# A change to a kernel

A Trainium2 kernel in raw Bass. Each change is traced through the code before it is run; then its result is given, and at the end why.

## The inputs

From the reference program:

~~~python
kernel_name = 'mk_adj_ffn_d1_adj_256_57b0e8'
~~~

The reference program's inputs, by name, type and shape:

~~~text
x: float32 [128, 128, 256]
adj: float32 [128, 128, 128]
L0_gnn_W: float32 [256, 256]
L0_gnn_a: float32 [512, 1]
L0_ffn_Wr: float32 [256, 8]
L0_ffn_br: float32 [8]
L0_ffn_W1: float32 [8, 256, 256]
L0_ffn_b1: float32 [8, 256]
L0_ffn_g1: float32 [8, 256]
L0_ffn_be1: float32 [8, 256]
L0_ffn_m1: float32 [8, 256]
L0_ffn_v1: float32 [8, 256]
L0_ffn_W2: float32 [8, 256, 256]
L0_ffn_b2: float32 [8, 256]
L0_ffn_g2: float32 [8, 256]
L0_ffn_be2: float32 [8, 256]
L0_ffn_m2: float32 [8, 256]
L0_ffn_v2: float32 [8, 256]
L0_ffn_Wo: float32 [8, 256, 256]
L0_ffn_bo: float32 [8, 256]
~~~

## The kernel

This version passes the check below. Parts that the changes do not touch are left out, as marked.

~~~python
from contextlib import ExitStack
import concourse.bass as bass
from concourse import mybir
F32 = mybir.dt.float32
F32R = mybir.dt.float32r
ALU = mybir.AluOpType
ACT = mybir.ActivationFunctionType
AX_X = mybir.AxisListType.X
P = 128
LN_EPS = 1e-5
ADJ_EPS = 1e-6
BN_EPS = 1e-3
SLOPE = 0.2
def wait(eng, sem, value):
    if isinstance(value, int) and value <= 0:
        return
    eng.wait_ge(sem, value)
def adj_ffn(nc, x, adj, gnn_w, gnn_a, wr, br, w1, b1, g1, be1, m1, v1, w2, b2, g2, be2, m2, v2, wo, bo, out):
    B, N, D = x.shape
    E = wr.shape[1]
    C = D // P
    GB = 4
    T = GB * N
    G = B // GB
    HB = GB // 2
    EC = E * C
    H = T // 2
    Q = 7
# ... lines 29 to 32 left out
    x1_dram = nc.dram_tensor("x1_scratch", (G, P, GB * D), F32, kind="Internal").ap()
    with ExitStack() as ctx:
        def sb(name, shape, dt=F32, stack=ctx):
            return stack.enter_context(nc.sbuf_tensor(name, shape, dt))
        def sem(name, stack=ctx):
            return stack.enter_context(nc.semaphore(name))
# ... lines 39 to 46 left out
        w_stage = sb("w_stage", [P, Q + 1, P])
        w_half = [w_stage[:, 2 * C * i:2 * C * (i + 1), :].rearrange("p q n -> p (q n)") for i in range(2)]
        bn_cols = sb("bn_cols", [P, 4, EC])
        last_st = sb("last_st", [P, GB, 6])
# ... lines 51 to 66 left out
        ps_wide = ctx.enter_context(nc.psum_tensor("ps_wide", [P, 2 * C, T], F32))
# ... lines 68 to 75 left out
        x1_loaded = sem("x1_loaded")
        xn_ready = sem("xn_ready")
        xT_ready = sem("xT_ready")
        xs_copied = sem("xs_copied")
        xs_sum = sem("xs_sum")
        xqhi_done = sem("xqhi_done")
        xqlo_done = sem("xqlo_done")
        X_GROUPS = ((0, 3), (3, 5), (5, 7))
        B11, T1, B21, T2, T4, T3, B22, B12 = range(Q + 1)
        def load_x1(sp, t):
            wait(sp, xT_ready, t)
            sp.dma_start(x1t[:, :, :].rearrange("p b d -> p (b d)"), x1_dram[t]).then_inc(x1_loaded, 16)
        def tile_normalise(dve, t):
            dve.wait_ge(x1_loaded, 16 * (t + 1))
            for b4 in range(GB):
                last = nc.vector.tensor_scalar(x1t[:, b4, :], x1t[:, b4, :], mean_all[:, t, b4:b4 + 1],
                                               rstd_all[:, t, b4:b4 + 1], ALU.subtract, ALU.mult)
            last.then_inc(xn_ready, 1)
        def tile_transpose(pe, t, ps_x):
            pe.wait_ge(xn_ready, t + 1)
            for c in range(C):
                for b4 in range(GB):
                    last = nc.tensor.transpose(ps_x[:, c, b4 * N:(b4 + 1) * N], x1t[:, b4, c * P:(c + 1) * P],
                                               ident[:, :])
            last.then_inc(xT_ready, 1)
        def tile_copy(act, t, ps_x):
            act.wait_ge(xT_ready, t + 1)
            wait(act, xqlo_done, 3 * t)
            for c, (first, step) in enumerate(((B11, B12 - B11), (B21, B22 - B21))):
                last = nc.scalar.activation(xs[:, first:first + step + 1:step, :],
                                            ps_x[:, c, :].rearrange("p (t n) -> p t n", n=H), ACT.Copy)
            last.then_inc(xs_copied, 1)
        def tile_sums(pool, t):
            pool.wait_ge(xs_copied, t + 1)
            nc.gpsimd.tensor_tensor(xs[:, T1, :], xs[:, B12, :], xs[:, B11, :], ALU.subtract).then_inc(xs_sum, 1)
            nc.gpsimd.tensor_tensor(xs[:, T3, :], xs[:, B22, :], xs[:, B12, :], ALU.subtract).then_inc(xs_sum, 1)
# ... lines 112 to 114 left out
            nc.gpsimd.tensor_tensor(xs[:, T4, :], xs[:, B21, :], xs[:, T2, :], ALU.subtract).then_inc(xs_sum, 1)
        def tile_high(act, t, group):
            act.wait_ge(xs_sum, 4 * (t + 1))
            q = slice(*X_GROUPS[group])
            nc.scalar.activation(xq_hi[:, q, :], xs[:, q, :], ACT.Copy).then_inc(xqhi_done, 1)
        def tile_low(dve, t, group):
            dve.wait_ge(xqhi_done, 3 * t + group + 1)
            q = slice(*X_GROUPS[group])
            nc.vector.tensor_tensor(xq_lo[:, q, :], xs[:, q, :], xq_hi[:, q, :].bitcast(F32),
                                    ALU.subtract).then_inc(xqlo_done, 1)
        def product(acc_ps, i, src_hi, src_lo, m, start, stop):
            cols = slice(m * P, (m + 1) * P)
# ... lines 127 to 138 left out
        with ExitStack() as sa:
            def sba(name, shape, dt=F32):
                return sb(name, shape, dt, sa)
            def ps(name, shape):
                return sa.enter_context(nc.psum_tensor(name, shape, F32))
# ... lines 144 to 175 left out
            ve2 = sba("ve2", [P, GB])
            x1s_low = sba("x1s_low", [P, HB, D])
            x1s_high = sba("x1s_high", [P, HB, D])
            ps_th = ps("ps_th", [P, GB * D])
            ps_xT = ps_th[:, :].rearrange("p (c t) -> p c t", c=C)
# ... lines 181 to 236 left out
            N_SMALL = 2 * 5 + 3
# ... lines 238 to 241 left out
            def ago(g, n):
                q = g[1] - n
                return (g[0] + q // 2, q % 2)
            def exists(g):
                return not isinstance(g[0], int) or 0 <= num(g) < G
            def over_groups(eng, step):
                for i in range(-2, 2 * K0):
                    step((i // 2, i % 2), 0)
# ... lines 250 to 255 left out
            def is_step(g, n):
                return isinstance(g[0], int) and num(g) == n
            BN_STEP = 0
# ... lines 259 to 263 left out
            def _(sp):
                def load_x(g):
                    p = g[1]
                    wait(sp, xn_done, num(g) - 1)
                    sp.dma_start(x_sb[p][:, :, :], x_g[num(g)]).then_inc(x_loaded[p], 16)
                load_x((0, 0))
                sp.dma_start(gw[:, :, 0:D], gnn_w.rearrange("(c p) n -> p c n", p=P)).then_inc(proj_loaded, 16)
                sp.dma_start(a_rows[:, :], gnn_a.rearrange("(r p) o -> r (p o)", p=P)).then_inc(proj_loaded, 16)
                load_x((0, 1))
                for layer, rows in enumerate(((g1, b1, be1, m1, v1), (g2, b2, be2, m2, v2))):
                    for i, r in enumerate(rows):
                        sp.dma_start(bn_rows[:, layer, i, :],
                                     r.rearrange("e (c p) -> (e c) p", p=P)).then_inc(small_loaded, 16)
                sp.dma_start(wr_sb[:, :, :], wr.rearrange("(c p) e -> p c e", p=P)).then_inc(small_loaded, 16)
                sp.dma_start(br_sb[:, :], br.partition_broadcast(P)).then_inc(small_loaded, 16)
                sp.dma_start(bo_sb[:, :], bo).then_inc(small_loaded, 16)
                def step(g, layer):
                    p = g[1]
                    if exists(ago(g, -2)):
                        load_x(ago(g, -2))
                    b = ago(g, 3)
                    if exists(b):
                        wait(sp, x1_done, num(b) + 1)
                        sp.dma_start(x1_dram[num(b)], x1[b[1]][:, :, :].rearrange("p b d -> p (b d)")
                                     ).then_inc(x1_stored[b[1]], 16)
                    r = ago(g, 1)
                    if exists(r):
                        wait(sp, x1_done, num(r) - 1)
                        sp.dma_start(res[r[1]][:, :, :], x_g[num(r)]).then_inc(res_loaded[r[1]], 16)
                    if exists(g):
                        wait(sp, p_done, num(g) - 1)
                        sp.dma_start(adj_sb[p][:, :, :], adj_g[num(g)]).then_inc(adj_loaded[p], 16)
                    if layer == 1 and p == 0:
                        e = g[0] - K0
                        sp.wait_ge(wq_done, e + 1)
                        w1_halves = w1[e].rearrange("(c p) (m n) -> c p m n", p=P, n=P)
                        sp.dma_start(w_stage[:, 0:Q + 1:Q, :], w1_halves[0]).then_inc(w_loaded, 16)
                        sp.dma_start(w_stage[:, 2:5:2, :], w1_halves[1]).then_inc(w_loaded, 16)
                    if layer == 2:
                        i = second(g)
                        sp.wait_ge(wq_done, E + 1)
                        sp.wait_ge(w_done, i + 1)
                        sp.dma_start(w_half[p].rearrange("p (c n) -> p c n", c=C),
                                     w2[i].rearrange("(c p) n -> p c n", p=P)).then_inc(w2_loaded[p], 16)
                    if is_step(g, 2 * K0 - 1):
                        sp.wait_ge(x1_stored[0], 16)
                        load_x1(sp, 0)
                for i in range(2 * K0):
                    step((i // 2, i % 2), 0)
                for layer, (low, high) in ((1, (K0, K1)), (2, (K1, K2))):
                    with sp.Fori(low, high) as k:
                        step((k, 0), layer)
                        step((k, 1), layer)
                for i in range(2 * K2, G + 3):
                    step((i // 2, i % 2), 0)
# ... lines 319 to 420 left out
            def _(act):
# ... lines 422 to 435 left out
                def step(g, layer):
                    p = g[1]
                    b = ago(g, 2)
                    if exists(b):
                        act.wait_ge(pT_ready, num(b) + 1)
                        wait(act, h_ready, num(b))
                        nc.scalar.activation(pT[:, :, :], ps_pT[:, :, :], ACT.Copy).then_inc(pT_copied, 1)
                    t = ago(g, 4)
                    if exists(t):
                        act.wait_ge(rstd2_done, num(t) + 1)
                        wait(act, acc_low_done, num(t))
                        for b4 in range(HB):
                            last = nc.scalar.activation(x1s_low[:, b4, :], x1[t[1]][:, b4, :], ACT.Copy,
                                                        scale=rstd_all[:, num(t), b4:b4 + 1])
                        last.then_inc(x1s_low_done, 1)
                    nxt = ago(g, -1)
                    if exists(nxt):
                        normalise(nxt)
                    a = ago(g, 1)
                    if exists(a):
                        r = a[1]
                        act.wait_ge(bias_done, num(a) + 1)
                        wait(act, e_max_done, num(a))
                        for b4 in range(GB):
                            nc.scalar.activation(e_sb[:, 0, b4, :], ps_s[:, b4, :], ACT.Exp,
                                                 bias=exp_bias[r][:, 0, b4:b4 + 1])
                            last = nc.scalar.activation(e_sb[:, 1, b4, :], ps_s[:, b4, :], ACT.Exp,
                                                        bias=exp_bias[r][:, 1, b4:b4 + 1], scale=SLOPE)
                        last.then_inc(e_done, 1)
                    if is_step(g, BN_STEP - 1):
                        act.wait_ge(bn_T, 1)
                        nc.scalar.activation(bn_in[:, :, :, :].rearrange("p l i k -> p (l i) k"), ps_bn,
                                             ACT.Copy).then_inc(bn_copied, 1)
                    if is_step(g, G):
                        tile_copy(act, 0, ps_x0)
                    if layer == 1 and p == 1:
                        e = g[0] - K0
                        act.wait_ge(wq_sum, 4 * (e + 1))
                        nc.scalar.activation(wq_hi[:, e, :, :], w_stage[:, 0:Q, :], ACT.Copy).then_inc(wq_hi_done, 1)
                    if layer == 2:
                        i = second(g)
                        act.wait_ge(w2_loaded[p], 16 * (g[0] - K1 + 1))
                        nc.scalar.activation(w_hi[:, i, :, :].rearrange("p c n -> p (c n)"),
                                             w_half[p], ACT.Copy).then_inc(w_hi_done, 1)
                    if exists(g):
                        act.wait_ge(wh_ready, num(g) + 1)
                        wait(act, h_ready, num(g) - 1)
                        nc.scalar.activation(wh[p][:, :, :], ps_wide[:, :, 0:D + 2], ACT.Copy).then_inc(wh_copied, 1)
                    if exists(nxt):
                        act.wait_ge(xnT_ready, num(nxt) + 1)
                        wait(act, wh_ready, num(nxt))
                        nc.scalar.activation(xnT[:, :, :], ps_xT, ACT.Copy).then_inc(xnT_copied, 1)
                over_groups(act, step)
                for group in range(3):
                    tile_high(act, 0, group)
            @block.vector
            def _(dve):
# ... lines 493 to 514 left out
                def step(g, layer):
# ... lines 516 to 519 left out
                    def stats_part(b4):
                        if exists(nxt):
                            stats_1(nxt, b4)
# ... lines 523 to 542 left out
                        stats_part(3)
                    else:
                        for b4 in range(GB):
                            stats_part(b4)
                    if is_step(g, G - 1):
                        dve.wait_ge(rstd2_done, 1)
                        tile_normalise(dve, 0)
                    b = ago(g, 2)
                    q = b[1]
                    t = ago(g, 3)
                    if exists(nxt):
                        dve.wait_ge(bnst1, num(nxt) + 1)
                    elif exists(b):
# ... lines 556 to 566 left out
                    if exists(b):
# ... lines 568 to 573 left out
                        for b4 in range(GB):
                            if b4 == HB:
                                dve.wait_ge(h_ready, num(b) + 1)
                            last = nc.vector.scalar_tensor_tensor(out=x1[q][:, b4, :], in0=ps_h[:, b4, :],
                                                                  scalar=rinv[:, b4:b4 + 1], in1=res[q][:, b4, :],
                                                                  op0=ALU.mult, op1=ALU.add)
                            if b4 == HB - 1:
                                last.then_inc(x1_low_done, 1)
                        last.then_inc(x1_done, 1)
                    with_stats = exists(b) and not is_step(b, G - 1)
                    if exists(a):
                        dve.wait_ge(e_done, num(a) + 1)
# ... lines 586 to 604 left out
                for group in range(3):
                    tile_low(dve, 0, group)
                dve.wait_ge(x1_done, G)
                for b4 in range(GB):
# ... lines 609 to 619 left out
            def _(pe):
# ... lines 621 to 632 left out
                last.then_inc(va_ready, 1)
                def project(g, graphs):
                    for b4 in graphs:
                        for c in range(C):
                            mm = nc.tensor.matmul(ps_wide[:, b4, 0:D + 2], xnT[:, c, b4 * N:(b4 + 1) * N],
                                                  gw[:, c, :], start=(c == 0), stop=(c == C - 1))
                    return mm
                def step(g, layer):
# ... lines 641 to 657 left out
                    if is_step(g, G):
                        pe.wait_ge(wh_copied, G)
                        tile_transpose(pe, 0, ps_x0)
                    if is_step(g, 0):
                        pe.wait_ge(va_copied, 1)
# ... lines 663 to 666 left out
                    if exists(b):
                        pe.wait_ge(pT_copied, num(b) + 1)
                        pe.wait_ge(wh_copied, num(b) + 1)
                        wait(pe, x1_done, num(b))
                        pe.wait_ge(xnT_copied, min(num(g) + 1, G) if isinstance(g[0], int) else num(g) + 1)
                        for b4 in range(GB):
                            last = nc.tensor.matmul(ps_h[:, b4, :], pT[:, b4, :], wh[b[1]][:, b4, 0:D], start=True,
                                                    stop=True)
                            if b4 == HB - 1:
                                last.then_inc(h_low_ready, 1)
                        last.then_inc(h_ready, 1)
# ... lines 678 to 695 left out
        with ExitStack() as sbk:
            def sbb(name, shape, dt=F32):
                return sb(name, shape, dt, sbk)
            def psb(name, shape):
                return sbk.enter_context(nc.psum_tensor(name, shape, F32))
# ... lines 701 to 724 left out
            ps_t = psb("ps_t", [P, C * T])
            ps_t_x = ps_t[:, :].rearrange("p (c n) -> p c n", c=C)
            def semb(name):
                return sem(name, sbk)
            w3_loaded = [semb(f"w3_loaded{i}") for i in range(2)]
            w3_hi_done = semb("w3_hi_done")
            w3_done = semb("w3_done")
            last_ve_done = semb("last_ve_done")
            last_rstd_done = semb("last_rstd_done")
            mean_rstd_done = semb("mean_rstd_done")
            feat_sum_done = semb("feat_sum_done")
            feat_done = semb("feat_done")
            featT_ready = semb("featT_ready")
# ... lines 738 to 745 left out
            w_rows_ready = semb("w_rows_ready")
            w_bc_done = semb("w_bc_done")
            w_nodeT_ready = semb("w_nodeT_ready")
            w_nodeT_copied = semb("w_nodeT_copied")
            bias_ready = semb("bias_ready")
            bias_out_done = semb("bias_out_done")
            p1_done = semb("p1_done")
            p2_done = semb("p2_done")
            p4_done = semb("p4_done")
            p7_done = semb("p7_done")
            p3_done = semb("p3_done")
            v1_done = semb("v1_done")
            v2_done = semb("v2_done")
            v3_done = semb("v3_done")
# ... lines 760 to 766 left out
            hi2_done = semb("hi2_done")
            lo2_done = semb("lo2_done")
            l3_done = semb("l3_done")
            res_loaded_b = semb("res_loaded_b")
            resb_done = semb("resb_done")
            out_done = semb("out_done")
            out_stored = semb("out_stored")
            UNITS = E * G
            LEAD = 3
            def unit(t, n):
                return (t + n // E, n % E)
            def uno(u):
                return E * u[0] + u[1]
            def exists_unit(u):
                return not isinstance(u[0], int) or 0 <= uno(u) < UNITS
            def over_tiles(eng, step):
                for n in range(LEAD + 1):
                    step(0, n)
                for n in range(LEAD + 1, LEAD + 1 + E):
                    step(0, n)
                with eng.Fori(1, G - 1) as t:
                    for n in range(LEAD + 1, LEAD + 1 + E):
                        step(t, n)
                for n in range(LEAD + 1, LEAD + 1 + E):
                    step(G - 1, n)
            def starts(u, n):
                return isinstance(u[0], int) and uno(u) == n
            block = sbk.enter_context(nc.Block())
            @block.sync
            def _(sp):
                for p in range(2):
                    sp.wait_ge(x1_stored[p], 16 * (G // 2))
                def body(t, last):
                    if not last:
                        load_x1(sp, t + 1)
                    if isinstance(t, int) and t == 0:
                        for e in range(E):
                            wait(sp, w3_done, e - 1)
                            sp.dma_start(w_half[e % 2].rearrange("p (c n) -> p c n", c=C),
                                         wo[e].rearrange("(c p) n -> p c n", p=P)).then_inc(w3_loaded[e % 2], 16)
                        sp.wait_ge(feat_sum_done, 1)
                    wait(sp, out_stored, 16 * t)
                    sp.dma_start(resb[:, :, :].rearrange("p b d -> p (b d)"), x1_dram[t]).then_inc(res_loaded_b, 16)
                    sp.wait_ge(out_done, 2 * (t + 1))
                    sp.dma_start(out_g[t], resb[:, :, :]).then_inc(out_stored, 16)
                body(0, False)
                with sp.Fori(1, G - 1) as t:
                    body(t, False)
                body(G - 1, True)
                sp.wait_ge(out_stored, 16 * G)
            @block.gpsimd
            def _(pool):
                p = (G - 1) % 2
                pool.wait_ge(last_stats_done, 1)
                nc.gpsimd.tensor_tensor(last_ve[:, :], last_mv[:, :, 1], eps_cols[:, :], ALU.add).then_inc(last_ve_done, 1)
                nc.gpsimd.tensor_tensor(mean_all[:, G - 1, :], last_mv[:, :, 0], ones_cols[:, :], ALU.mult)
                pool.wait_ge(last_ve_done, 1)
                nc.gpsimd.tensor_tensor(rstd_all[:, G - 1, :], last_ve[:, :], minus_half[:, 0:GB],
                                        ALU.pow).then_inc(last_rstd_done, 1)
                pool.wait_ge(last_rstd_done, 1)
                nc.gpsimd.tensor_tensor(mean_rstd[:, :, :], mean_all[:, :, :], rstd_all[:, :, :],
                                        ALU.mult).then_inc(mean_rstd_done, 1)
                for e in range(E):
                    pool.wait_ge(w3_hi_done, e + 1)
                    nc.gpsimd.tensor_tensor(wo_lo[:, e, :, :].rearrange("p c n -> p (c n)"), w_half[e % 2],
                                            wo_hi[:, e, :, :].rearrange("p c n -> p (c n)").bitcast(F32),
                                            ALU.subtract).then_inc(w3_done, 1)
                pool.wait_ge(bias_out_done, 1)
                def body(t, last):
                    pool.wait_ge(res_loaded_b, 16 * (t + 1))
                    nc.gpsimd.tensor_tensor(resb[:, :, :], resb[:, :, :],
                                            bias_out[:, None, :].to_broadcast([P, GB, D]),
                                            ALU.add).then_inc(resb_done, 1)
                    if not last:
                        tile_sums(pool, t + 1)
                body(0, False)
                with pool.Fori(1, G - 1) as t:
                    body(t, False)
                body(G - 1, True)
            @block.scalar
            def _(act):
                def high_1(u):
                    act.wait_ge(z1_done, uno(u) + 1)
                    act.wait_ge(z2_done, uno(u) + 1)
                    wait(act, l2_done, C * uno(u))
                    nc.scalar.activation(h1_hi[:, :, :], z[:, :, :], ACT.Relu).then_inc(hi1_done, 1)
                def copy_sum(u, slot, m, done):
                    cols = slice(C * u[1] + m, C * u[1] + m + 1)
                    nc.scalar.activation(v[:, slot, :], ps_l1[:, 0, 0:H], ACT.Identity, bias=bn_cols[:, 1, cols],
                                         scale=bn_cols[:, 0, cols]).then_inc(done, 1)
                def relu_2(u, m):
                    act.wait_ge(l2_done, C * uno(u) + m + 1)
                    if m == 0:
                        wait(act, lo2_done, uno(u))
                    cols = slice(C * u[1] + m, C * u[1] + m + 1)
                    nc.scalar.activation(h2[:, m, :], ps_l2[:, m, :], ACT.Relu, bias=bn_cols[:, 3, cols],
                                         scale=bn_cols[:, 2, cols]).then_inc(r2_done, 1)
                def high_2(u):
                    act.wait_ge(m2_done, uno(u) + 1)
                    wait(act, l3_done, 2 * (uno(u) - 1))
                    nc.scalar.activation(h2_hi[u[1] % 2][:, :, :], h2w[:, :, :], ACT.Copy).then_inc(hi2_done, 1)
                def step(t, n):
                    new, prev, old = unit(t, n), unit(t, n - 1), unit(t, n - 2)
                    if exists_unit(prev):
                        high_1(prev)
                    if starts(new, 2):
                        act.wait_ge(featT_ready, 1)
                        nc.scalar.activation(featT[:, :, :], ps_t[:, 0:D].rearrange("p (c n) -> p c n", c=C),
                                             ACT.Copy, scale=1.0 / B).then_inc(featT_copied, 1)
                    if exists_unit(new):
                        act.wait_ge(p1_done, uno(new) + 1)
                        wait(act, z1_done, uno(new))
                        copy_sum(new, 0, 0, v1_done)
                    if exists_unit(old):
                        relu_2(old, 1)
                    if new[1] == E - 1 and exists_unit(unit(t, n + 1)):
                        act.wait_ge(p2_done, uno(new) + 1)
                        tile_high(act, unit(t, n + 1)[0], 0)
                    if exists_unit(new):
                        act.wait_ge(p4_done, uno(new) + 1)
                        copy_sum(new, 1, 0, v2_done)
                    if starts(new, 2):
                        act.wait_ge(neg_max_done, 1)
                        nc.scalar.activation(e_w[:, :], logits[:, :], ACT.Exp, bias=neg_max[:, :]).then_inc(e_w_done, 1)
                        act.wait_ge(w_rows_ready, 1)
                        nc.scalar.activation(w_bc[:, :, :], ps_y[:, :, :].rearrange("p b (e n) -> p (b e) n", n=P),
                                             ACT.Copy).then_inc(w_bc_done, 1)
                        act.wait_ge(w_nodeT_ready, 1)
                        nc.scalar.activation(w_nodeT[:, :], ps_t[0:E, 0:P], ACT.Copy).then_inc(w_nodeT_copied, 1)
                    if exists_unit(old):
                        high_2(old)
                    if new[1] == E - 1 and exists_unit(unit(t, n + 1)):
                        tile_high(act, unit(t, n + 1)[0], 1)
                    if exists_unit(new):
                        act.wait_ge(p7_done, uno(new) + 1)
                        wait(act, z2_done, uno(new))
                        copy_sum(new, 2, 1, v3_done)
                    if starts(new, 2):
                        act.wait_ge(bias_ready, 1)
                        nc.scalar.activation(bias_out[:, :], ps_t[:, T:T + D], ACT.Copy).then_inc(bias_out_done, 1)
                    if exists_unit(prev):
                        relu_2(prev, 0)
                    if new[1] == E - 2 and exists_unit(unit(t, n + 2)):
                        tile_copy(act, unit(t, n + 2)[0], ps_t_x)
                    if new[1] == E - 1 and exists_unit(unit(t, n + 1)):
                        act.wait_ge(p3_done, uno(new) + 1)
                        tile_high(act, unit(t, n + 1)[0], 2)
                    if isinstance(new[0], int) and uno(new) < E // 2:
                        for e in range(2 * uno(new), 2 * uno(new) + 2):
                            act.wait_ge(w3_loaded[e % 2], 16 * (e // 2 + 1))
                            nc.scalar.activation(wo_hi[:, e, :, :].rearrange("p c n -> p (c n)"), w_half[e % 2],
                                                 ACT.Copy).then_inc(w3_hi_done, 1)
                over_tiles(act, step)
            @block.vector
            def _(dve):
                def sum_2(u):
                    e = u[1]
                    dve.wait_ge(v3_done, uno(u) + 1)
                    wait(dve, lo1_done, uno(u))
                    nc.vector.scalar_tensor_tensor(out=z[:, 1, :].rearrange("p (t n) -> p t n", n=H),
                                                   in0=ps_l1[:, :, H:T], scalar=bn_cols[:, 0, C * e + 1:C * e + 2],
                                                   in1=v[:, 2:3, :].to_broadcast([P, 2, H]), op0=ALU.mult,
                                                   op1=ALU.add).then_inc(z2_done, 1)
                def sum_1(u):
                    e = u[1]
                    dve.wait_ge(p3_done, uno(u) + 1)
                    dve.wait_ge(v2_done, uno(u) + 1)
                    nc.vector.scalar_tensor_tensor(out=z[:, 0, :], in0=ps_l1[:, 1, :],
                                                   scalar=bn_cols[:, 0, C * e:C * e + 1],
                                                   in1=v[:, 0:2, :].rearrange("p t n -> p (t n)"), op0=ALU.mult,
                                                   op1=ALU.add).then_inc(z1_done, 1)
                def low_1(u):
                    dve.wait_ge(hi1_done, uno(u) + 1)
                    nc.vector.scalar_tensor_tensor(out=h1_lo[:, :, :], in0=z[:, :, :], scalar=0.0,
                                                   in1=h1_hi[:, :, :].bitcast(F32), op0=ALU.max,
                                                   op1=ALU.subtract).then_inc(lo1_done, 1)
                def gate_2(u):
                    e = u[1]
                    dve.wait_ge(r2_done, C * (uno(u) + 1))
                    nc.vector.tensor_tensor(h2w[:, :, :].rearrange("p c (b n) -> p (c b) n", n=N),
                                            h2[:, :, :].rearrange("p c (b n) -> p (c b) n", n=N),
                                            w_bc[:, e:e + 1, :].to_broadcast([P, C * GB, N]),
                                            ALU.mult).then_inc(m2_done, 1)
                def low_2(u):
                    p = u[1] % 2
                    dve.wait_ge(hi2_done, uno(u) + 1)
                    nc.vector.tensor_tensor(h2_lo[p][:, :, :], h2w[:, :, :], h2_hi[p][:, :, :].bitcast(F32),
                                            ALU.subtract).then_inc(lo2_done, 1)
                def out_add(t, half):
                    g = slice(half * HB, (half + 1) * HB)
                    dve.wait_ge(l3_done, 2 * E * t + 2 * E - 1 + half)
                    dve.wait_ge(resb_done, t + 1)
                    nc.vector.tensor_tensor(resb[:, g, :], ps_y[:, g, :], resb[:, g, :],
                                            ALU.add).then_inc(out_done, 1)
                def feature_mean():
                    dve.wait_ge(acc_done, 1)
                    dve.wait_ge(last_rstd_done, 1)
                    add_group(G - 1)
                    dve.wait_ge(mean_rstd_done, 1)
                    nc.vector.reduce_sum(mean_sum[:, :], mean_rstd[:, :, :].rearrange("p g b -> p (g b)"), AX_X)
                    dve.wait_ge(acc_done, 2)
                    nc.vector.tensor_reduce(feat_sum[:, :], acc[:, :, :].rearrange("p b d -> p d b"), AX_X,
                                            ALU.add).then_inc(feat_sum_done, 1)
                    dve.wait_ge(feat_sum_done, 1)
                    nc.vector.tensor_scalar(feat[:, :], feat_sum[:, :], mean_sum[:, :], None,
                                            ALU.subtract).then_inc(feat_done, 1)
                def gate_softmax():
# ... lines 974 to 977 left out
                    nc.vector.tensor_reduce(neg_max[:, :], logits[:, :], AX_X, ALU.max,
                                            negate=True).then_inc(neg_max_done, 1)
                    dve.wait_ge(e_w_done, 1)
                    nc.vector.reduce_sum(e_sum[:, :], e_w[:, :], AX_X).then_inc(e_sum_done, 1)
# ... lines 982 to 984 left out
                    nc.vector.tensor_scalar(w_node[:, :], e_w[:, :], e_rinv[:, :], None,
                                            ALU.mult).then_inc(w_node_done, 1)
                def step(t, n):
                    new, prev, old = unit(t, n), unit(t, n - 1), unit(t, n - 2)
                    done = unit(t, n - LEAD)
                    if exists_unit(prev):
                        low_1(prev)
                    if starts(new, 1):
                        feature_mean()
                    if starts(new, 2):
                        gate_softmax()
                        dve.wait_ge(w_bc_done, 1)
                    if exists_unit(old):
                        gate_2(old)
                    if new[1] == E - 1 and exists_unit(unit(t, n + 1)):
                        tile_low(dve, unit(t, n + 1)[0], 0)
                    if done[1] == E - 1 and exists_unit(done):
                        out_add(done[0], 0)
                        out_add(done[0], 1)
                    if exists_unit(new):
                        sum_2(new)
                    if exists_unit(old):
                        low_2(old)
                    if new[1] == E - 1 and exists_unit(unit(t, n + 1)):
                        tile_low(dve, unit(t, n + 1)[0], 1)
                    if exists_unit(new):
                        sum_1(new)
                    if new[1] == E - 1 and exists_unit(unit(t, n + 1)):
                        tile_low(dve, unit(t, n + 1)[0], 2)
                    if new[1] == E - 4 and exists_unit(unit(t, n + 4)):
                        tile_normalise(dve, unit(t, n + 4)[0])
                over_tiles(dve, step)
            @block.tensor
            def _(pe):
                def strassen(out_ps, e, q, start, stop):
                    terms = ((wq_hi, xq_hi), (wq_lo, xq_hi), (wq_hi, xq_lo))
                    for n, (w, x) in enumerate(terms):
                        mm = nc.tensor.matmul(out_ps, w[:, e, q, :], x[:, q, :], start=start and n == 0,
                                              stop=stop and n == len(terms) - 1, skip_group_check=True)
                    return mm
                a_sum, a_p4 = ps_l1[:, 0, 0:H], ps_l1[:, 0, H:T]
                x_p2, x_p5 = ps_l1[:, 1, 0:H], ps_l1[:, 1, H:T]
                def layer_2(u, m):
                    product(ps_l2[:, m, :], u[1], h1_hi, h1_lo, m, True, True).then_inc(l2_done, 1)
                def layer_3(u, half):
                    e = u[1]
                    hi, lo = h2_hi[e % 2], h2_lo[e % 2]
                    per_bank = T // D
                    for b4 in range(half * HB, (half + 1) * HB):
                        cols = slice(b4 * N, (b4 + 1) * N)
                        terms = [(h, w, c) for c in range(C) for h, w in ((hi, wo_hi), (hi, wo_lo), (lo, wo_hi))]
                        for k, (h, w, c) in enumerate(terms):
                            mm = nc.tensor.matmul(ps_y[:, b4, :], h[:, c, cols], w[:, e, c, :],
                                                  start=(e == 0 and k == 0 and b4 % per_bank == 0),
                                                  stop=(e == E - 1 and k == len(terms) - 1
                                                        and b4 % per_bank == per_bank - 1))
                    mm.then_inc(l3_done, 1)
                def step(t, n):
                    new, prev, done = unit(t, n), unit(t, n - 1), unit(t, n - LEAD)
                    e, tile = new[1], new[0]
                    if exists_unit(new):
                        if e == 0:
                            pe.wait_ge(xqlo_done, 3 * tile + 1)
                        wait(pe, z2_done, uno(new))
                        strassen(a_sum, e, 0, True, False).then_inc(p1_done, 1)
                        wait(pe, z1_done, uno(new))
                        strassen(x_p5, e, 1, True, False)
                        strassen(x_p2, e, 2, False, False).then_inc(p2_done, 1)
                    if starts(new, 2):
                        pe.wait_ge(feat_done, 1)
                        for c in range(C):
                            last = nc.tensor.transpose(ps_t[:, c * P:(c + 1) * P], feat[:, c * P:(c + 1) * P],
                                                       ident[:, :])
                        last.then_inc(featT_ready, 1)
                        pe.wait_ge(featT_copied, 1)
                        for c in range(C):
                            last = nc.tensor.matmul(ps_t[:, T:T + E], featT[:, c, :], wr_sb[:, c, :],
                                                    start=(c == 0), stop=(c == C - 1))
                        last.then_inc(logits_ready, 1)
                    if exists_unit(done):
                        pe.wait_ge(lo2_done, uno(done) + 1)
                        if starts(done, done[1]) and uno(done) < E:
                            pe.wait_ge(w3_done, uno(done) + 1)
                        if done[1] == 0:
                            wait(pe, out_done, 2 * done[0])
                        if starts(done, 0):
                            pe.wait_ge(w_bc_done, 1)
                        layer_3(done, 0)
                    if exists_unit(new):
                        pe.wait_ge(v1_done, uno(new) + 1)
                        if e == 0:
                            pe.wait_ge(xqlo_done, 3 * tile + 2)
                        strassen(a_sum, e, 3, False, False)
                        strassen(a_p4, e, 4, False, False).then_inc(p4_done, 1)
                    if starts(new, 2):
                        pe.wait_ge(w_node_done, 1)
                        w_rows = ps_y[:, :, :].rearrange("p b (e n) -> p (b e) n", n=P)
                        for k in range(E):
                            last = nc.tensor.matmul(w_rows[:, k, :], w_node[:, k:k + 1].to_broadcast([P, P]),
                                                    ident[:, :], start=True, stop=True)
                        last.then_inc(w_rows_ready, 1)
                        nc.tensor.transpose(ps_t[0:E, 0:P], w_node[:, :], ident[:, :]).then_inc(w_nodeT_ready, 1)
                        pe.wait_ge(w_nodeT_copied, 1)
                        nc.tensor.matmul(ps_t[:, T:T + D], w_nodeT[:, :], bo_sb[:, :], start=True,
                                         stop=True).then_inc(bias_ready, 1)
                    if exists_unit(done):
                        layer_3(done, 1)
                    if exists_unit(new):
                        pe.wait_ge(v2_done, uno(new) + 1)
                        if e == 0:
                            pe.wait_ge(xqlo_done, 3 * tile + 3)
                        strassen(a_sum, e, 5, False, True).then_inc(p7_done, 1)
                    if exists_unit(prev):
                        pe.wait_ge(lo1_done, uno(prev) + 1)
                        wait(pe, r2_done, C * uno(prev))
                        layer_2(prev, 0)
                    if exists_unit(new):
                        pe.wait_ge(z2_done, uno(new) + 1)
                        strassen(x_p5, e, 6, False, True).then_inc(p3_done, 1)
                    if exists_unit(prev):
                        layer_2(prev, 1)
                    if e == E - 3 and exists_unit(unit(t, n + 3)):
                        wait(pe, xs_copied, unit(t, n + 3)[0])
                        if isinstance(tile, int) and tile == 0:
                            pe.wait_ge(bias_out_done, 1)
                        tile_transpose(pe, unit(t, n + 3)[0], ps_t_x)
                over_tiles(pe, step)
_INS = ["x", "adj", "L0_gnn_W", "L0_gnn_a", "L0_ffn_Wr", "L0_ffn_br", "L0_ffn_W1", "L0_ffn_b1", "L0_ffn_g1",
        "L0_ffn_be1", "L0_ffn_m1", "L0_ffn_v1", "L0_ffn_W2", "L0_ffn_b2", "L0_ffn_g2", "L0_ffn_be2", "L0_ffn_m2",
        "L0_ffn_v2", "L0_ffn_Wo", "L0_ffn_bo"]
def kernel(**inputs):
    import numpy as _np
    import concourse.bacc as _bacc
    from concourse.bass_utils import run_bass_kernel_spmd as _run
    nc = _bacc.Bacc("TRN2", target_bir_lowering=False, num_devices=1)
    arrays, args = {}, []
    for name in _INS:
        a = _np.ascontiguousarray(inputs[name])
        arrays[f"in_{name}"] = a
        args.append(nc.dram_tensor(f"in_{name}", a.shape, mybir.dt.from_np(a.dtype), kind="ExternalInput").ap())
    out = nc.dram_tensor("out_0", inputs["x"].shape, F32, kind="ExternalOutput").ap()
# ... lines 1126 to 1129 left out
~~~

## The check

Each version is built for the chip and then run in the instruction-level simulator with its race detector on. The run must end, and the outputs must be finite and agree with the reference within bounds. A version can fail by a data race, a semaphore race, a deadlock, NaN or inf, wrong values, a read of memory that it has not written, or a refusal by the build. The simulator fills memory that was never written with NaN and refuses most reads of bytes that still belong to an earlier tile. The race detector takes semaphore waits and drains, with what follows from them, as order. Queue order serves between TensorE's matmuls and transposes, except in the row-tile case below; on another engine it does not order a compute instruction's write after an earlier compute instruction's read, whatever the distance. It also counts as data races, when nothing orders them, two engines on one PSUM bank and 32-partition quadrant, reads included; two matmuls from different row tiles of one tiling mode into one bank and quadrant; and two Pool instructions in which different Q7 cores both read or both write the same 16 partitions, the cores being counted from each operand's start partition. A wait on an engine's compute instruction covers its earlier compute instructions. Most reads of SBUF or PSUM bytes last written under another tensor's name are refused, padding included.

## Change 1, to the kernel above

~~~diff
--- before.py
+++ after.py
@@ -80,19 +80,19 @@
         xs_sum = sem("xs_sum")
         xqhi_done = sem("xqhi_done")
         xqlo_done = sem("xqlo_done")
-        X_GROUPS = ((0, 3), (3, 5), (5, 7))
+        X_GROUPS = ((0, 1), (1, 5), (5, 7))
         B11, T1, B21, T2, T4, T3, B22, B12 = range(Q + 1)
         def load_x1(sp, t):
             wait(sp, xT_ready, t)
             sp.dma_start(x1t[:, :, :].rearrange("p b d -> p (b d)"), x1_dram[t]).then_inc(x1_loaded, 16)
-        def tile_normalise(dve, t):
+        def tile_normalise(dve, t, graphs):
             dve.wait_ge(x1_loaded, 16 * (t + 1))
-            for b4 in range(GB):
+            for b4 in graphs:
                 last = nc.vector.tensor_scalar(x1t[:, b4, :], x1t[:, b4, :], mean_all[:, t, b4:b4 + 1],
                                                rstd_all[:, t, b4:b4 + 1], ALU.subtract, ALU.mult)
             last.then_inc(xn_ready, 1)
         def tile_transpose(pe, t, ps_x):
-            pe.wait_ge(xn_ready, t + 1)
+            pe.wait_ge(xn_ready, 2 * (t + 1))
             for c in range(C):
                 for b4 in range(GB):
                     last = nc.tensor.transpose(ps_x[:, c, b4 * N:(b4 + 1) * N], x1t[:, b4, c * P:(c + 1) * P],
@@ -546,7 +546,8 @@
                             stats_part(b4)
                     if is_step(g, G - 1):
                         dve.wait_ge(rstd2_done, 1)
-                        tile_normalise(dve, 0)
+                        tile_normalise(dve, 0, range(HB))
+                        tile_normalise(dve, 0, range(HB, GB))
                     b = ago(g, 2)
                     q = b[1]
                     t = ago(g, 3)
@@ -750,7 +751,6 @@
             bias_ready = semb("bias_ready")
             bias_out_done = semb("bias_out_done")
             p1_done = semb("p1_done")
-            p2_done = semb("p2_done")
             p4_done = semb("p4_done")
             p7_done = semb("p7_done")
             p3_done = semb("p3_done")
@@ -784,11 +784,12 @@
                     step(0, n)
                 for n in range(LEAD + 1, LEAD + 1 + E):
                     step(0, n)
-                with eng.Fori(1, G - 1) as t:
+                with eng.Fori(1, G - 2) as t:
                     for n in range(LEAD + 1, LEAD + 1 + E):
                         step(t, n)
-                for n in range(LEAD + 1, LEAD + 1 + E):
-                    step(G - 1, n)
+                for t in range(G - 2, G):
+                    for n in range(LEAD + 1, LEAD + 1 + E):
+                        step(t, n)
             def starts(u, n):
                 return isinstance(u[0], int) and uno(u) == n
             block = sbk.enter_context(nc.Block())
@@ -867,8 +868,8 @@
                     nc.scalar.activation(h2_hi[u[1] % 2][:, :, :], h2w[:, :, :], ACT.Copy).then_inc(hi2_done, 1)
                 def step(t, n):
                     new, prev, old = unit(t, n), unit(t, n - 1), unit(t, n - 2)
-                    if exists_unit(prev):
-                        high_1(prev)
+                    if exists_unit(old):
+                        relu_2(old, 1)
                     if starts(new, 2):
                         act.wait_ge(featT_ready, 1)
                         nc.scalar.activation(featT[:, :, :], ps_t[:, 0:D].rearrange("p (c n) -> p c n", c=C),
@@ -877,11 +878,13 @@
                         act.wait_ge(p1_done, uno(new) + 1)
                         wait(act, z1_done, uno(new))
                         copy_sum(new, 0, 0, v1_done)
-                    if exists_unit(old):
-                        relu_2(old, 1)
                     if new[1] == E - 1 and exists_unit(unit(t, n + 1)):
-                        act.wait_ge(p2_done, uno(new) + 1)
                         tile_high(act, unit(t, n + 1)[0], 0)
+                    if new[1] == 0 and exists_unit(new) and not starts(new, 0):
+                        act.wait_ge(p3_done, uno(new))
+                        tile_high(act, new[0], 2)
+                    if exists_unit(prev):
+                        high_1(prev)
                     if exists_unit(new):
                         act.wait_ge(p4_done, uno(new) + 1)
                         copy_sum(new, 1, 0, v2_done)
@@ -895,22 +898,19 @@
                         nc.scalar.activation(w_nodeT[:, :], ps_t[0:E, 0:P], ACT.Copy).then_inc(w_nodeT_copied, 1)
                     if exists_unit(old):
                         high_2(old)
-                    if new[1] == E - 1 and exists_unit(unit(t, n + 1)):
-                        tile_high(act, unit(t, n + 1)[0], 1)
                     if exists_unit(new):
                         act.wait_ge(p7_done, uno(new) + 1)
                         wait(act, z2_done, uno(new))
                         copy_sum(new, 2, 1, v3_done)
+                    if new[1] == E - 1 and exists_unit(unit(t, n + 1)):
+                        tile_high(act, unit(t, n + 1)[0], 1)
                     if starts(new, 2):
                         act.wait_ge(bias_ready, 1)
                         nc.scalar.activation(bias_out[:, :], ps_t[:, T:T + D], ACT.Copy).then_inc(bias_out_done, 1)
                     if exists_unit(prev):
                         relu_2(prev, 0)
-                    if new[1] == E - 2 and exists_unit(unit(t, n + 2)):
-                        tile_copy(act, unit(t, n + 2)[0], ps_t_x)
-                    if new[1] == E - 1 and exists_unit(unit(t, n + 1)):
-                        act.wait_ge(p3_done, uno(new) + 1)
-                        tile_high(act, unit(t, n + 1)[0], 2)
+                    if new[1] == E - 4 and exists_unit(unit(t, n + 4)):
+                        tile_copy(act, unit(t, n + 4)[0], ps_t_x)
                     if isinstance(new[0], int) and uno(new) < E // 2:
                         for e in range(2 * uno(new), 2 * uno(new) + 2):
                             act.wait_ge(w3_loaded[e % 2], 16 * (e // 2 + 1))
@@ -988,31 +988,34 @@
                     new, prev, old = unit(t, n), unit(t, n - 1), unit(t, n - 2)
                     done = unit(t, n - LEAD)
                     if exists_unit(prev):
-                        low_1(prev)
-                    if starts(new, 1):
-                        feature_mean()
+                        sum_1(prev)
                     if starts(new, 2):
                         gate_softmax()
                         dve.wait_ge(w_bc_done, 1)
                     if exists_unit(old):
                         gate_2(old)
+                    if new[1] == 0 and exists_unit(new) and not starts(new, 0):
+                        tile_low(dve, new[0], 2)
                     if new[1] == E - 1 and exists_unit(unit(t, n + 1)):
                         tile_low(dve, unit(t, n + 1)[0], 0)
+                    if exists_unit(prev):
+                        low_1(prev)
+                    if starts(new, 1):
+                        feature_mean()
                     if done[1] == E - 1 and exists_unit(done):
                         out_add(done[0], 0)
-                        out_add(done[0], 1)
+                    if exists_unit(old):
+                        low_2(old)
                     if exists_unit(new):
                         sum_2(new)
-                    if exists_unit(old):
-                        low_2(old)
                     if new[1] == E - 1 and exists_unit(unit(t, n + 1)):
                         tile_low(dve, unit(t, n + 1)[0], 1)
-                    if exists_unit(new):
-                        sum_1(new)
-                    if new[1] == E - 1 and exists_unit(unit(t, n + 1)):
-                        tile_low(dve, unit(t, n + 1)[0], 2)
-                    if new[1] == E - 4 and exists_unit(unit(t, n + 4)):
-                        tile_normalise(dve, unit(t, n + 4)[0])
+                    if done[1] == E - 1 and exists_unit(done):
+                        out_add(done[0], 1)
+                    if new[1] == 1 and exists_unit(unit(t, n + E - 1)):
+                        tile_normalise(dve, unit(t, n + E - 1)[0], range(HB))
+                    if new[1] == 2 and exists_unit(unit(t, n + E - 2)):
+                        tile_normalise(dve, unit(t, n + E - 2)[0], range(HB, GB))
                 over_tiles(dve, step)
             @block.tensor
             def _(pe):
@@ -1047,9 +1050,21 @@
                             pe.wait_ge(xqlo_done, 3 * tile + 1)
                         wait(pe, z2_done, uno(new))
                         strassen(a_sum, e, 0, True, False).then_inc(p1_done, 1)
+                    if exists_unit(done):
+                        pe.wait_ge(lo2_done, uno(done) + 1)
+                        if starts(done, done[1]) and uno(done) < E:
+                            pe.wait_ge(w3_done, uno(done) + 1)
+                        if done[1] == 0:
+                            wait(pe, out_done, 2 * done[0])
+                        if starts(done, 0):
+                            pe.wait_ge(w_bc_done, 1)
+                        layer_3(done, 0)
+                    if exists_unit(new):
                         wait(pe, z1_done, uno(new))
+                        if e == 0:
+                            pe.wait_ge(xqlo_done, 3 * tile + 2)
                         strassen(x_p5, e, 1, True, False)
-                        strassen(x_p2, e, 2, False, False).then_inc(p2_done, 1)
+                        strassen(x_p2, e, 2, False, False)
                     if starts(new, 2):
                         pe.wait_ge(feat_done, 1)
                         for c in range(C):
@@ -1061,19 +1076,8 @@
                             last = nc.tensor.matmul(ps_t[:, T:T + E], featT[:, c, :], wr_sb[:, c, :],
                                                     start=(c == 0), stop=(c == C - 1))
                         last.then_inc(logits_ready, 1)
-                    if exists_unit(done):
-                        pe.wait_ge(lo2_done, uno(done) + 1)
-                        if starts(done, done[1]) and uno(done) < E:
-                            pe.wait_ge(w3_done, uno(done) + 1)
-                        if done[1] == 0:
-                            wait(pe, out_done, 2 * done[0])
-                        if starts(done, 0):
-                            pe.wait_ge(w_bc_done, 1)
-                        layer_3(done, 0)
                     if exists_unit(new):
                         pe.wait_ge(v1_done, uno(new) + 1)
-                        if e == 0:
-                            pe.wait_ge(xqlo_done, 3 * tile + 2)
                         strassen(a_sum, e, 3, False, False)
                         strassen(a_p4, e, 4, False, False).then_inc(p4_done, 1)
                     if starts(new, 2):
@@ -1098,16 +1102,15 @@
                         pe.wait_ge(lo1_done, uno(prev) + 1)
                         wait(pe, r2_done, C * uno(prev))
                         layer_2(prev, 0)
+                        layer_2(prev, 1)
+                    if e == 3 and exists_unit(unit(t, n + E - 3)):
+                        wait(pe, xs_copied, unit(t, n + E - 3)[0])
+                        if isinstance(tile, int) and tile == 0:
+                            pe.wait_ge(bias_out_done, 1)
+                        tile_transpose(pe, unit(t, n + E - 3)[0], ps_t_x)
                     if exists_unit(new):
                         pe.wait_ge(z2_done, uno(new) + 1)
                         strassen(x_p5, e, 6, False, True).then_inc(p3_done, 1)
-                    if exists_unit(prev):
-                        layer_2(prev, 1)
-                    if e == E - 3 and exists_unit(unit(t, n + 3)):
-                        wait(pe, xs_copied, unit(t, n + 3)[0])
-                        if isinstance(tile, int) and tile == 0:
-                            pe.wait_ge(bias_out_done, 1)
-                        tile_transpose(pe, unit(t, n + 3)[0], ps_t_x)
                 over_tiles(pe, step)
 _INS = ["x", "adj", "L0_gnn_W", "L0_gnn_a", "L0_ffn_Wr", "L0_ffn_br", "L0_ffn_W1", "L0_ffn_b1", "L0_ffn_g1",
         "L0_ffn_be1", "L0_ffn_m1", "L0_ffn_v1", "L0_ffn_W2", "L0_ffn_b2", "L0_ffn_g2", "L0_ffn_be2", "L0_ffn_m2",
~~~

### Trace

1. The diff, in order:
   - `X_GROUPS` becomes (0,1), (1,5), (5,7), over slots of xs, xq_hi and xq_lo.
   - `tile_normalise` takes `graphs`, so xn_ready rises twice per tile and `tile_transpose` waits for 2(t+1).
   - The first phase calls it twice for tile 0.
   - p2_done goes.
   - `over_tiles` runs its loop to G-2 and unrolls two tiles.
   - ScalarE: high_1 and relu_2(old, 1) swap places, high group 1 follows v3, high group 2 moves to the next tile's unit 0, and tile_copy moves to E-4 (xs, ps_t).
   - VectorE: sum_1 moves to the next step, low_1/low_2/out_add move, and normalise moves from E-4 to units 1 and 2 (x1t, x1_loaded).
   - TensorE: layer_3(done, 0) moves before slot 1, the group-1 wait moves up, layer_2 halves sit together, and the transpose moves to e == 3 (ps_t).
   - The sync and Pool blocks of the second phase are untouched.

2. Constants. `w_bc` copies ps_y (GB·D columns) as (E, P) blocks, so E·128 = 4·D. `ps_t_x` and the `T // D` split, with C = D/128, fit D = 256, N = 128, T = 512, C = 2, E = 8. LEAD = 3. Let u = 8t + n be the global step; `new` is unit u and `done` is unit u-3. G is large: the first phase uses is_step(g, G) beyond its K0..K2 loops, and the W1 and W2 loops each span several pairs of groups.

3. Loop bounds. Could a register tile run past G-1? Normalise uses `unit(t, n + E - 1)[0]` at n = 9, giving t + 2. With t at most G-3 in the loop, the highest tile is G-1. At t = G-2 the unit number is 8G, so the static test drops it. The transpose at n = 11 also names t + 2, and tile_copy at n = 4 names t + 1. Tiles 1..G-1 are each covered once.

4. Group edges. ScalarE writes xq_hi slot 0 at e = 7; does TensorE still read slot 0 there? The p1_done wait for that unit, inside the preceding copy_sum branch, covers slot 0's matmuls. Group 1 (slots 1 to 4) now follows `act.wait_ge(p7_done, uno(new) + 1)`, which covers slots 1 to 5. Group 2 follows `act.wait_ge(p3_done, uno(new))`, the previous unit's last product, so slots 5 and 6 are free. TensorE reads slots 1 and 2 after xqlo_done 3·tile + 2, slot 5 after 3·tile + 3. Counts and order agree, and p2_done has no remaining waiter.

5. sum_1(prev) moved. z[:, 0] was read by low_1(old) on VectorE and queue order does not serve a write after a read. sum_2(prev), earlier on that queue, waited `lo1_done, uno(u)`, which covers it and, through hi1_done, high_1(old). ps_l1 bank 1 is rewritten by slots 1 and 2 only after `wait(pe, z1_done, uno(new))`. Bank 0 may be written meanwhile, but sum_1 reads `ps_l1[:, 1, :]` only.

6. layer_2 halves together: does half 1 overwrite ps_l2 while relu_2(old, 1) reads it? `wait(pe, r2_done, C * uno(prev))` counts both halves of old, so the bank is free. relu_2(old, 1) runs first in ScalarE's step, before anything that needs layer_2(prev).

7. Normalise and its supply. Can VectorE's earlier wait on x1_loaded be met? VectorE at unit (t, 1), step u = 8t + 1, normalises tile t + 1:
   `dve.wait_ge(x1_loaded, 16 * (t + 1))` with the argument t + 1, hence 16(t + 2).
   The increments come only from `load_x1`: one for tile 0 in the first phase, then one at the head of each sync `body`.

8. First trip, u = 1, tile 1: the wait is 32. Sync `body(0, False)` begins with load_x1(sp, 1), waiting for xT_ready 1, which the first phase's transpose gives. x1_loaded goes 16 to 32. feature_mean, which sync's feat_sum_done wait needs, precedes normalise in step 1. This trip passes; the second half at u = 2 repeats the same met wait.

9. Second trip, u = 9, tile 2: the wait is 48. The third load is load_x1(sp, 2) in sync `body(1, ...)`. Before it, body(0) ends with `sp.wait_ge(out_done, 2 * (t + 1))`, that is out_done ≥ 2. Who raises out_done? Only `out_add` on VectorE. Its guard is `done[1] == E - 1`; done = (0, 7) requires u - 3 = 7, so u = 10.

10. Order on VectorE. Step 9 contains `if new[1] == 1 and exists_unit(unit(t, n + E - 1)): tile_normalise(...)`, with unit(0, 16) = (2, 0), which exists for G above 2. Both out_add(0, 0) and out_add(0, 1) come in step 10, behind the blocked wait. VectorE waits for x1_loaded 48; sync waits for out_done 2 before issuing that load; out_done stays 0 because VectorE is stopped. A true cycle. Before the change normalise of tile 2 stood at u = 12, after out_add at u = 10.

11. Could another queue break it? load_x1 has no other caller in the second phase: sync is the only one, its body is printed whole, and the first-phase call runs once for tile 0. DMA issue follows the sync queue's waits, and the Trainium skill's DMA page places any semaphore wait on the issuing sequencer before dispatch. x1_loaded therefore stops at 32.

12. Do earlier steps stop sooner? At u = 2, VectorE's sum_1(1) needs p3(1), issued in TensorE's step 1. gate_softmax needs logits, which TensorE issues after slots 1 and 2 have z1(1). ScalarE's high_1(1) needs z1, z2 and earlier l2, all available. layer_3(0, 0) at u = 3 needs lo2(0) and w3_done 1, from steps 2 and 0. Several helper bodies (add_group, gate_softmax, tile_sums, product) are partly left out; none can raise out_done on the printed semaphores before step 10.

13. Weighing: group edges, PSUM banks and z ordering close. The sync–VectorE cycle at u = 9 is met on every schedule, independent of timing. The forecast is a hang with VectorE at x1_loaded ≥ 48 and sync at out_done ≥ 2.

Verdict before the run: it deadlocks (chance of passing: 3 in 100).

### Result

The version deadlocked.

~~~text
DeadlockException: Deadlock detected!
simulate(): machine quiescent with 44 timeline(s) still parked — deadlock:
  core 0 I-2636: parked on SemWait { wait: SyncWait { sync_type: semaphore, id: 213, ant_name: Some("out_done"), wait_mode: sem_ge_imm, wait_value: Some(2), wait_reg: None }, receive_overhead_ns: 0 }
  core 0 I-2714: parked on SemWait { wait: SyncWait { sync_type: semaphore, id: 211, ant_name: Some("res_loaded_b"), wait_mode: sem_ge_reg, wait_value: None, wait_reg: Some("Pool_tmp_2711") }, receive_overhead_ns: 35 }
  core 0 I-2954: parked on SemWait { wait: SyncWait { sync_type: semaphore, id: 202, ant_name: Some("z1_done"), wait_mode: sem_ge_imm, wait_value: Some(10), wait_reg: None }, receive_overhead_ns: 8 }
  core 0 I-3672: parked on SemWait { wait: SyncWait { sync_type: semaphore, id: 107, ant_name: Some("x1_loaded"), wait_mode: sem_ge_imm, wait_value: Some(48), wait_reg: None }, receive_overhead_ns: 7 }
  core 0 I-4719: parked on SemWait { wait: SyncWait { sync_type: semaphore, id: 202, ant_name: Some("z1_done"), wait_mode: sem_ge_imm, wait_value: Some(10), wait_reg: None }, receive_overhead_ns: 29 }
[cut]
~~~

## Trying a fix

Steps 8 to 11 found this: I-3672 is VectorE's normalise of tile 2 at x1_loaded 48, I-2636 is sync at out_done 2. The waits for z1_done 10 follow, since sum_1 of unit 9 is behind the stopped VectorE; Pool's res_loaded_b wait lacks sync's next load.

~~~diff
--- before.py
+++ after.py
@@ -1013,6 +1013,6 @@
                     if done[1] == E - 1 and exists_unit(done):
                         out_add(done[0], 1)
-                    if new[1] == 1 and exists_unit(unit(t, n + E - 1)):
-                        tile_normalise(dve, unit(t, n + E - 1)[0], range(HB))
+                    if new[1] == 2 and exists_unit(unit(t, n + E - 2)):
+                        tile_normalise(dve, unit(t, n + E - 2)[0], range(HB))
                     if new[1] == 2 and exists_unit(unit(t, n + E - 2)):
                         tile_normalise(dve, unit(t, n + E - 2)[0], range(HB, GB))
~~~

At unit 2 both out_add calls precede the first normalise, so sync can pass out_done 2 and issue the load for 48. Before them VectorE needs only sum_1, low_1, low_2 and sum_2, whose producers are already issued. Each tile still gives two xn_ready increments before the transpose at e == 3, and the highest tile stays G - 1. The main risk is a race among the many moved products that the deadlock hid. Chance of passing: 87 in 100.

The patched version passed the check.

The run confirms that normalising behind both `out_add` calls opens the cycle, and shows no race or wrong value; the patched version was not run on a chip. The forecast's "needs only" is false: `gate_2` also precedes both `out_add` calls, which themselves wait on `l3_done` and `resb_done`. Its "already issued" is false as well: in step 10 `sum_2` waits for `v3_done` 11, whose products come behind TensorE's wait for `z1_done` 10, raised by `sum_1` at the head of VectorE's same step. That order is no cycle. The patch cures the fault but gives up the halves' spread over two units. Units 2 and 3 would keep it, untested.

## Why change 1 failed

A wait can be met only if no increment it needs depends on something later in the waiting engine's own queue. Here `load_x1(sp, t + 1)` heads a sync body, behind the previous body's wait for `out_done`, which `out_add` on VectorE raises. Before the change the normalise stood in unit 4, after both halves of `out_add` in unit 2.

A chip would hang too (not run): the cycle is in the code's own waits.

The trace in hindsight. The forecast before the first run was right, by the true cause; steps 9 and 10 decide it and hold.

Step 7 is false in "one at the head of each sync `body`": `if not last` excludes `body(G - 1, True)`. The deadlock is unaffected.

Step 2's sizes, E = 8 among them, are inferred from shapes; the printed semaphore values fit them. Step 12 rests partly on left-out bodies; the result settles that no earlier wait stopped VectorE before unit 9. The ordering closures of steps 4 to 6 gain support from the patched version, which keeps those lines, on the simulator only.

To carry over. When a consumer is moved earlier in a software pipeline, list what the producing queue waits for before it issues that load, and check that none of it depends, directly or through other queues, on what the consumer's own queue does after the moved wait.
